# A change to a kernel

A Trainium2 kernel in raw Bass. Each change is traced through the code before it is run; then its result is given, and at the end why.

## The inputs

From the reference program:

~~~python
kernel_name = 'mk_xattn_ffn_d1_seqx_r4_8ee709'
~~~

The reference program's inputs, by name, type and shape:

~~~text
x: float32 [1, 2048, 256]
ctx_1024: float32 [1, 1601, 256]
mask_BxS2_ik0: int32 [1, 1601]
L0_xattn_Wq: float32 [256, 256]
L0_xattn_Wk: float32 [256, 256]
L0_xattn_Wv: float32 [256, 256]
L0_xattn_Wo: float32 [256, 256]
L0_xattn_Wg: float32 [256, 256]
L0_xattn_bg: float32 [256]
L0_ffn_gate_w: float32 [256, 8]
L0_ffn_w1: float32 [8, 256, 128]
L0_ffn_w2: float32 [8, 128, 256]
L0_ffn_w3: float32 [8, 256, 128]
~~~

## The kernel

This version passes the check below. Parts that the changes do not touch are left out, as marked.

~~~python
from contextlib import ExitStack
import numpy as np
import concourse.bass as bass
from concourse import mybir
F32 = mybir.dt.float32
BF16 = mybir.dt.bfloat16
F32R = mybir.dt.float32r
I32 = mybir.dt.int32
ALU = mybir.AluOpType
ACT = mybir.ActivationFunctionType
AX_X = mybir.AxisListType.X
P = 128
TOK, KEYS, D, H, DK = 2048, 1601, 256, 16, 16
E, HID = 8, 128
CH = 512
NC = TOK // CH
TPC = CH // P
NT = TOK // P
KT = (KEYS + P - 1) // P
KD = D // P
KP = 1602
G = H // 4
O_BANK = 7
ORDER = (1, 2, 3, 0)
POS = {c: p for p, c in enumerate(ORDER)}
NSLOT = 2
MASKED = -(2.0 ** 99)
FLOOR = -1.0e20
TINY = 1.0e-30
PASS = 1 / 2.4
READ_ACT, READ_DVE, SIGNAL, DRAIN = 50, 65, 30, 170
RELOAD, SWITCH, HOP, LOAD, PIECE = 107, 110, 2500, 9000, 3000
SPREAD = 0.6
AHEAD = 1000
TOLERANCE = 100
MOST = {"st": 3, "mx": 5}
PATIENCE = {"turn": 1000, "route": 3000, "project": 6000, "weights": 0, "feed": 4000}
EPS = 1e-5
VW = DK + 1
Y_BANKS = (5, 6)
Q_PARTS = (0, 0, 1)
HALF = P // 2
K_PARTS = (0, 1, 0)
HP = H // 2
GP = 2
ROW_MASK = len(Q_PARTS) * DK
ROW_MAX = HALF - 2
ROWS = HALF
KEYS_OF = ((0, 1), (2,), (3,), ())
FIRST_M = (1, 0, 0, 0)
FIRST_TILE = (0, 8, 12, KT, KT)
ARRIVE = {"x": 5500, "wk": 6800, "wq": 8000, "wv": 12000, "wg": 18000, "ctx": (6800, 8500, 20000, 22000)}
def key_tiles(c):
    return min(TPC * (c + 1), KT)
def key_rows(j):
    return min(P, KEYS - P * j)
def chunk_keys(c):
    return min(CH, KEYS - CH * c)
def unit_width(n, j):
    return CH - max(0, P * (j - TPC * ORDER[n // G]))
def max_pieces(n):
    c, out = ORDER[n // G], []
    for qt in range(TPC):
        i = TPC * c + qt
        seen = min(P * (i + 1), KEYS)
        spans = [(0, min(seen, CH))]
        if seen > CH:
            pieces = -(-(seen - CH) // CH)
            width = -(-(seen - CH) // (2 * pieces)) * 2
            spans += [(min(CH + width * k, seen - width), width) for k in range(pieces)]
        for slot, (k0, w) in enumerate(spans):
            for h in range(4):
                out.append((qt, h, k0, w, i < KT and k0 + w == seen, slot))
    return out
def early(e):
    return POS[e[3]] == 0 if e[1] == "q" else e[3] in KEYS_OF[0]
def fast(e):
    return early(e) and e[2] == 0
def on_dve(e):
    return e[0] == "norm" and e[1] == 0 and POS[e[2]] == 0
def projections(p):
    c = ORDER[p]
    norm = [("bn", 0, c), ("stat", 0, c), ("norm", 0, c)]
    turn = [("xT0", c, 0), ("xT0", c, 1)]
    gate = [("gate", c, 0), ("gate", c, 1)]
    values = [("v", t) for t in range(FIRST_TILE[p], FIRST_TILE[p + 1])]
    if p == 0:
        select = {(w, k): [("sel", w, k, pair) for pair in range(4)] for w, k in (("k", 0), ("k", 1), ("q", c))}
        return [*norm, ("kq", "k", 0, 0), ("kq", "k", 0, 1), *select["k", 0], *turn, *select["k", 1], ("kq", "q", 0, c),
                ("kq", "k", 1, 0), *select["q", c], ("kq", "k", 1, 1), ("kload", p), ("kq", "q", 1, c), ("qload", p), *values, *gate]
    steps = [*norm]
    for k in KEYS_OF[p]:
        steps += [("kq", "k", 0, k), ("kq", "k", 1, k), ("kload", p)]
    half = len(values) // 2
    return [*steps, *values[:half], *turn, ("kq", "q", 0, c), ("kq", "q", 1, c), ("qload", p), *values[half:], *gate, ("sigmoid", c)]
def router(c):
    return [("gT", c, 0), ("gT", c, 1), ("wo", c, 0), ("wo", c, 1), ("bn", 1, c), ("stat", 1, c),
            ("norm", 1, c), ("xT1", c, 0), ("xT1", c, 1), ("logits", c), ("rexp", c), ("rank0", c), ("rank1", c),
            ("rank", c), ("sT", c)]
# ... lines 100 to 115 left out
def finish(c):
    return [(kind, c, part) for part in range(2) for kind in ("yT", "out")]
def consumer(e):
    kind = e[0]
    if kind == "kq":
        return "dve" if early(e) else "act"
    if kind == "sel":
        return ("act", "dve")[e[3] % 2]
    if kind in ("v", "xT0", "st", "mT", "sT"):
        return "act"
    if kind in ("gT", "xT1"):
        return "act" if POS[e[1]] < NC - 1 else "dve"
    return "dve" if kind in ("gate", "mx", "oT", "wo", "logits", "a", "b", "yT") else None
def pe_time(e):
    kind = e[0]
    if kind == "kq":
        return 8 * PASS * (chunk_keys(e[3]) if e[1] == "k" else CH)
    if kind == "st":
        return PASS * unit_width(e[2], e[3]) + 25
    if kind == "mx":
        return PASS * max_pieces(e[1])[e[2]][3] + 25
    if kind == "pv":
        return 4 * PASS * unit_width(e[2], e[3]) + 60
    return {"sel": 460, "v": 860, "gate": 1720, "wo": 1720, "xT0": 450, "xT1": 450, "gT": 450, "oT": 450, "sT": 450, "mT": 230,
            "logits": 900, "a": 1380, "b": 1380, "y": 1400, "yT": 500}.get(kind, 0)
def read_time(e):
    kind, per = e[0], (1 / 1.2, READ_ACT) if consumer(e) == "act" else (1 / 0.96, READ_DVE)
    if kind == "kq":
        return (2 if consumer(e) == "act" else 1) * (per[0] * (chunk_keys(e[3]) if e[1] == "k" else CH) + per[1])
    if kind == "st":
        return per[0] * unit_width(e[2], e[3]) + per[1]
    if kind == "mx":
        return per[0] * max_pieces(e[1])[e[2]][3] + per[1]
    if kind in ("v", "logits"):
        return per[0] * D + per[1]
    return per[0] * CH + per[1] + (450 if kind == "oT" else 90 if kind in ("a", "b", "wo", "gate", "yT") else 0)
ALONE = {"bn": ("dve", 750), "stat": ("dve", 1350), "mred": ("dve", 170),
# ... lines 153 to 155 left out
THEN = {"stat": 1050, "mred": 1100, "mT": 2300, "xs": 2300, "ws": 2700, "h": 1200, "hl": 1200, "gm": 750, "norm": 2100}
def make_plan():
# ... lines 158 to 161 left out
    values = []
# ... lines 163 to 179 left out
    }
    total = sum(pe_time(("mx", n, k)) for n in range(NC * G) for k in range(pieces[n]))
    share = [sum(pe_time(("mx", n, k)) for n in range(G * p, G * (p + 1)) for k in range(pieces[n])) / total for p in range(NC)]
    due, before = {}, 0.0
    for p in range(2, NC):
        steps = projections(p)
        before += share[p - 2]
        for i, e in enumerate(steps):
            due[e] = before + share[p - 1] * SPREAD * i / len(steps)
    plan, places, done, others = [], {}, {}, {"pool": [(9500.0, -1, ("v_ones",))], "sp": []}
    lane, last, column, seen = [0.0, 0.0], 0.0, False, 0.0
    free = {"act": 0.0, "dve": 0.0, "pool": 0.0}
    bank_free, bank_user = [0.0] * 8, [None] * 8
    loaded, norm, stage_free, kq_count, kq_index = 0.0, None, [0.0, 0.0], 0, {}
    def all_st(n):
        return [("st", last_unit[n], n, key_tiles(ORDER[n // G]) - 1, h) for h in range(4)]
    def needs(e):
        kind = e[0]
        if kind in ("bn", "stat", "norm"):
# ... lines 199 to 247 left out
        if kind in ("logits", "rexp", "rank0", "rank1", "rank", "sT"):
# ... lines 249 to 263 left out
        if kind in ("a", "b"):
# ... lines 265 to 279 left out
    def arrival(e):
        kind = e[0]
        if kind == "bn" and not e[1]:
            return ARRIVE["x"] if POS[e[2]] == 0 else 20000
        if kind == "kq":
            return ARRIVE["ctx"][e[3]] if e[1] == "k" else ARRIVE["wq"]
        return {"v": ARRIVE["wv"], "gate": ARRIVE["wg"]}.get(kind, 0)
    def start(e):
# ... lines 288 to 291 left out
        at = max([done[d] for d in needs(e)], default=0.0)
        at = max(at, arrival(e))
# ... lines 294 to 296 left out
            return at
        if e[0] == "kq":
            at = max(at, stage_free[kq_count % 2] - pe_time(e))
        if e[0] in ("st", "mx"):
            at = max(at, lane[half(e)], last + 4)
        else:
            at = max(at, *lane)
        if consumer(e):
            at = max(at, min(bank_free[b] for b in banks(e)) + SIGNAL)
        if e[0] in MOST:
            most = MOST[e[0]] if "maxima" in streams else 6
            held = sorted((bank_free[b] for b in range(7) if bank_user[b] and bank_user[b][0] == e[0]), reverse=True)
            if len(held) >= most:
                at = max(at, held[most - 1] + SIGNAL)
        if column != (e[0] == "pv"):
            at += SWITCH
        return at
    def banks(e):
        return range(5) if feeding else range(7)
    def serve(engine, at, cost):
        free[engine] = max(free[engine], at) + cost
        return free[engine]
    def on_pool(e, at):
        begin = max(free["pool"], at)
        others["pool"].append((begin, len(plan), e))
        return serve("pool", at, THEN[e[0]])
    def on_sp(e, at):
        others["sp"].append((at, len(plan), e))
    def alone(e, at):
        nonlocal loaded
        kind = e[0]
        if kind in ALONE:
# ... lines 329 to 331 left out
        if kind in THEN:
            at = on_pool(e, at) + 60
        elif kind in ("kload", "qload"):
# ... lines 335 to 340 left out
        elif kind in ("prologue_end", "out"):
# ... lines 342 to 347 left out
        kind = e[0]
        if kind == "bn":
            norm = e[1:]
        elif kind in ("xT0", "xT1") and e[2] == 1:
# ... lines 352 to 357 left out
        idle = at > max(last, *lane) + 1
        end = at + pe_time(e) + (RELOAD if idle else 0)
        if kind in ("st", "mx"):
# ... lines 361 to 365 left out
        done[e] = end + DRAIN
        engine = consumer(e)
# ... lines 368 to 403 left out
    def deadline(name, e, at):
        if name == "maxima" and e[1] >= G * (NC - 1):
            return first_at[e] + 5000
        if name in ("scores", "maxima") and consumer(e) and e[0] != "mT":
            return free[consumer(e)] - pe_time(e) - DRAIN - (AHEAD if name == "scores" else 0)
        if name == "values" and e[0] == "pv":
            more = sum(len(g) for g in streams["scores"] if g[0][1] <= e[1] + 1) if "scores" in streams else 0
            return free["act"] + more * 476 - pe_time(e) - 400
        if name == "project" and loads_made < 4:
            return first_at[e] + 500
        return first_at[e] + PATIENCE.get(name, 0)
# ... lines 415 to 432 left out
        _, name, e, at = best
# ... lines 434 to 443 left out
def half(e):
    return (e[4] if e[0] == "st" else max_pieces(e[1])[e[2]][1]) % 2 if e[0] in ("st", "mx") else 0
def build(nc, x, ctx_t, mask, wq_t, wk_t, wv_t, wo_t, wg_t, bg, gate_w, w1, w2, w3, out):
    plan, units, places, others = make_plan()
    item_at = {}
    for engine in ("act", "dve"):
# ... lines 450 to 466 left out
    with ExitStack() as ctx:
        def sb(name, shape, dt, stack=ctx):
            return stack.enter_context(nc.sbuf_tensor(name, shape, dt))
        def sem(name):
            return ctx.enter_context(nc.semaphore(name))
        def scratch(name, shape, dt):
            return nc.dram_tensor(name, shape, dt, kind="Internal").ap()
# ... lines 474 to 481 left out
        vaug = sb("vaug", [P, KT * H * VW + 16], F32)
        kaug0 = sb("kaug0", [P, HP, CH], F32R)
        probs = sb("probs", [P, NSLOT, 4, CH], F32)
# ... lines 485 to 496 left out
        ident = sb("ident", [P, P], F32)
        eye_b = sb("eye_b", [P, 3, P], BF16)
        tri_b = sb("tri_b", [P, 3, P], BF16)
        lower = sb("lower", [P, E, E], F32)
# ... lines 501 to 509 left out
        minus_half = sb("minus_half", [P, TPC], F32)
# ... lines 511 to 539 left out
        h_lo = sb("h_lo", [P, 2, CH], F32R)
        words = probs[:, :, :, :].rearrange("p s h q -> p (s h q)")
        y_sb = words[:, 0:4 * CH].rearrange("p (s a q) -> p s a q", s=2, a=KD)
        idle_rows = qaug[:, 1, :, :].rearrange("p h q -> p (h q)")
        aug_rows = idle_rows[0:ROWS - ROW_MASK, 0:KP]
        ones_all = idle_rows[:, KP:KP + CH]
        sel = idle_rows[:, KP + CH:KP + 2 * CH].rearrange("p (s j) -> p s j", s=4)
        mark = idle_rows[:, KP + 2 * CH:KP + 2 * CH + 2 * P].rearrange("p (s j) -> p s j", s=2)
        mask_i = words[:, 0:KEYS].bitcast(I32)
        scale_bc = qaug[:, 0, :, :].bitcast(F32)
        vflat = vaug[:, 0:KT * H * VW].rearrange("p (t h w) -> p t h w", t=KT, h=H)
        ident_b = eye_b[:, 1, :]
        psum = {i: ctx.enter_context(nc.psum_tensor(f"bank{i}", [P, CH], F32)) for i in range(8)}
        def bank_of(e):
            return psum[places[e][0]]
        def keys_at(b, rows, hp, k0, w):
            side = kaug0[b:b + rows, hp, k0:k0 + w] if k0 < CH else kaug1[b:b + rows, hp, k0 - CH:k0 - CH + w]
            return side
        def made(e):
            return (act_full if consumer(e) == "act" else dve_full), item_at[e] + 1
        def taken(e):
            return (act_read if consumer(e) == "act" else dve_read), item_at[e] + 1
        ld = {k: sem(f"ld_{k}") for k in ("wk", "wq", "wv", "wg", "bg", "wo", "gw", "mask", "w1", "w3", "w2")}
        ld_ctx = [sem(f"ld_ctx{i}") for i in range(NC)]
        ld_x = [sem(f"ld_x{i}") for i in range(NC)]
        consts = sem("consts")
        aug_src = sem("aug_src")
        spot_ready = sem("spot_ready")
        sel_ready = sem("sel_ready")
        aug_k = sem("aug_k")
        aug_q = sem("aug_q")
        v_ones = sem("v_ones")
        pmax_set = sem("pmax_set")
        bias_ready = sem("bias_ready")
        act_full = sem("act_full")
        act_read = sem("act_read")
        dve_full = sem("dve_full")
        dve_read = sem("dve_read")
        hi_ready = sem("hi_ready")
        lo_ready = sem("lo_ready")
        parts_out = [sem(f"parts_out{i}") for i in range(2)]
        k_landed = [sem(f"k_landed{i}") for i in range(NC)]
        q_landed = [sem(f"q_landed{i}") for i in range(NC)]
        var_ready = sem("var_ready")
        rstd_ready = sem("rstd_ready")
# ... lines 585 to 611 left out
        def xn_user(i):
            second, c = next(k for k, at in norm_at.items() if at == i)
            return ("xT1" if second else "xT0", c, 1)
        def sel_dst(e):
            _, what, c, pair = e
            if what == "q":
                return qaug[:, 0, pair, :]
            return kaug0[:, pair, :] if c == 0 else kaug1[:, pair, CH * (c - 1):CH * c]
        def lower_part(engine, e):
            i, (_, what, m, c) = kq_at[e], e
            w = min(CH, KEYS - CH * c) if what == "k" else CH
            parts = stage[i % 2]
            engine.wait_ge(hi_ready, i + 1)
            if consumer(e) == "act":
                engine.wait_ge(*taken(e))
            left = rest[:, 0:w] if consumer(e) == "act" else bank_of(e)[:, 0:w]
            return engine.tensor_tensor(parts[:, 1, 0:w], left, parts[:, 0, 0:w], ALU.subtract)
        def lower_made(e):
            if consumer(e) == "dve":
                return taken(e)
            return lo_ready, sum(1 for other, i in kq_at.items() if consumer(other) == "act" and i <= kq_at[e])
        def parts_left(e):
            i = kq_at[e]
            return parts_out[i % 2], 16 * sum(1 for o, k in kq_at.items() if not fast(o) and k % 2 == i % 2 and k <= i)
        @block.sync
        def _(sp):
            def tiles(w):
                return w.rearrange("(a p) n -> p a n", p=P)
            def keys_in(c):
                k0, k1 = CH * c, min(CH * (c + 1), KEYS)
                sp.dma_start(ctx_sb[:, :, k0:k1], tiles(ctx_t)[:, :, k0:k1]).then_inc(ld_ctx[c], 16)
            def weights_in(name, dst, src):
                sp.dma_start(dst[:, :, :], tiles(src)).then_inc(ld[name], 16)
            def rows_in(c):
                xv = x.rearrange("(t p) d -> p t d", p=P)
                sp.dma_start(x_sb[:, TPC * c:TPC * (c + 1), :], xv[:, TPC * c:TPC * (c + 1), :]).then_inc(ld_x[c], 16)
            weights_in("wk", wk_sb, wk_t)
            keys_in(0)
            keys_in(1)
            sp.wait_ge(ld_ctx[0], 16)
            weights_in("wv", wv_sb, wv_t)
            sp.wait_ge(aug_src, 1)
            sp.wait_ge(bias_ready, 1)
            for half in range(2):
                b, above = HALF * half + ROW_MASK, HALF * (half + 1)
                for dst, k0, w in ((kaug0[b:above, 4:HP, :], 0, CH), (kaug1[b:above, 4:HP, :], CH, KP - CH),
                                   (kaug1[b:above, 0:4, CH:KP - CH], 2 * CH, KP - 2 * CH)):
                    sp.dma_start(dst.bitcast(F32), aug_rows[:, k0:k0 + w].bitcast(F32).unsqueeze(1).to_broadcast([above - b, 4, w])).then_inc(aug_k, 16)
            weights_in("wg", wg_sb, wg_t)
            keys_in(2)
            rows_in(ORDER[1])
            keys_in(3)
# ... lines 664 to 667 left out
            for e in others["sp"]:
                kind = e[0]
                if kind == "kq":
                    i, (_, what, m, c) = kq_at[e], e
                    w = min(CH, KEYS - CH * c) if what == "k" else CH
                    parts = k_parts if what == "k" else q_parts
                    sp.wait_ge(hi_ready, i + 1)
                    sp.wait_ge(*lower_made(e))
                    sp.dma_start(parts[:, P * m:P * (m + 1), CH * c:CH * c + w].rearrange("a p q -> p a q"),
                                 stage[i % 2][:, :, 0:w].bitcast(F32)).then_inc(parts_out[i % 2], 16)
                elif kind in ("kload", "qload"):
                    p, what = e[1], kind[0]
                    chunks = KEYS_OF[p] if what == "k" else (ORDER[p],)
                    for c in chunks:
                        for m in range(FIRST_M[p], 2):
                            sp.wait_ge(*parts_left(("kq", what, m, c)))
                    if what == "q" and p == 1:
                        sp.wait_ge(aug_k, 96)
                        sp.wait_ge(aug_q, 32)
                        sp.wait_ge(*made(last_sel))
                    if what == "q" and p < 2:
                        sp.wait_ge(*taken(("sel", "q", ORDER[0], 0)))
                        heads = 4 if p == 0 else HP
                        for half in range(2):
# ... lines 692 to 698 left out
                    for r in range(len(Q_PARTS)):
                        for half in range(2):
                            b = HALF * half + DK * r
                            for c in chunks:
# ... lines 703 to 710 left out
                                sp.dma_start(dst.bitcast(F32), src.rearrange("(h b d) q -> b d h q", b=2, d=DK)[half][:, hp0:HP]
                                             ).then_inc((k_landed if what == "k" else q_landed)[p], 16)
                elif kind == "prologue_end":
                    for engine in ("act", "dve"):
                        sp.wait_ge(*taken(early_of[engine]))
                    for s in range(2):
                        sp.wait_ge(*parts_left([o for o in kq_list if not fast(o) and kq_at[o] % 2 == s][-1]))
                    for part, name, src in ((0, "w1", w1), (1, "w3", w3)):
                        dst = w_sb[:, :, part, :].rearrange("p e (a h) -> p e a h", a=KD)
                        for a in range(KD):
                            sp.dma_start(dst[:, :, a, :], src[:, P * a:P * (a + 1), :].rearrange("e p h -> p e h")
                                         ).then_inc(ld[name], 16)
                    sp.dma_start(w_sb[:, :, 2, :], w2.rearrange("e h d -> h e d")).then_inc(ld["w2"], 16)
                elif kind == "sT":
                    c = e[1]
# ... lines 726 to 737 left out
                elif kind == "out":
                    _, c, part = e
                    t0 = TPC * c + 2 * part
                    sp.wait_ge(*taken(("yT", c, part)))
                    sp.dma_start(out.rearrange("(t p) d -> p t d", p=P)[:, t0:t0 + 2, :], x_sb[:, t0:t0 + 2, :]).then_inc(out_done, 16)
            sp.wait_ge(out_done, 32 * NC)
        @block.gpsimd
        def _(pool):
            def select(dst, src, pattern, base, mult, op, fill):
                return pool.affine_select(out=dst, in_=src, compare_op=op, fill=fill, base=base,
                                          pattern=pattern, channel_multiplier=mult)
            pool.memset(aug_rows.bitcast(F32), 1.0).then_inc(aug_src, 1)
            pool.memset(ones_all.bitcast(F32), 1.0).then_inc(aug_src, 1)
            pool.memset(ident[:, :], 0.0).then_inc(consts, 1)
            pool.memset(minus_half[:, :], -0.5).then_inc(consts, 1)
            pool.memset(sel[:, :, :].bitcast(F32), 0.0).then_inc(sel_ready, 1)
            pool.memset(mark[:, :, :].bitcast(F32), 0.0).then_inc(sel_ready, 1)
            pool.wait_ge(consts, 2)
            select(ident[:, :], ident[:, :], [[-1, P]], 0, 1, ALU.not_equal, 1.0).then_inc(consts, 1)
            marks = mark[:, :, :].bitcast(F32).rearrange("p a (b r) -> p a b r", b=2)
            pool.wait_ge(sel_ready, 2)
            pool.memset(marks[:, 0, :, ROW_MASK:ROW_MASK + 1], 1.0).then_inc(sel_ready, 1)
            pool.memset(marks[:, 1, :, ROW_MASK + 1:ROWS], 1.0).then_inc(sel_ready, 1)
            pool.wait_ge(spot_ready, 1)
            places_of = sel[:, :, :].rearrange("p s (b r d) -> p s b r d", b=2, r=HALF // DK)
            own = spot[:, :].rearrange("p (b d) -> p b d", b=2)
            for s, parts in ((0, K_PARTS), (2, Q_PARTS)):
                for part in range(2):
                    for r in (r for r in range(len(parts)) if parts[r] == part):
                        pool.tensor_copy(places_of[:, s + part, :, r, :], own).then_inc(sel_ready, 1)
            pool.memset(eye_b[:, :, :], 0.0).then_inc(consts, 1)
            pool.memset(tri_b[:, :, :], 0.0).then_inc(consts, 1)
            pool.memset(lower[:, :, :], 1.0).then_inc(consts, 1)
            pool.wait_ge(consts, 6)
            for i in range(3):
                select(eye_b[:, i, :], eye_b[:, i, :], [[-1, P]], HALF * (i - 1), 1, ALU.not_equal, 1.0).then_inc(consts, 1)
                select(tri_b[:, i, :], tri_b[:, i, :], [[-1, P]], HALF * (i - 1), 1, ALU.is_ge, MASKED).then_inc(consts, 1)
            select(lower[:, :, :], lower[:, :, :], [[1, E], [-1, E]], 0, 0, ALU.is_gt, 0.0).then_inc(consts, 1)
            norms = 0
            for e in others["pool"]:
                kind = e[0]
                if kind == "v_ones":
                    pool.memset(vaug[:, :], 1.0).then_inc(v_ones, 1)
                elif kind == "stat":
                    norms += 1
                    pool.wait_ge(var_ready, norms)
                    if norms > 1:
                        pool.wait_ge(xn_ready, norms - 1)
                    pool.tensor_tensor(rstd[:, :], var_e[:, :], minus_half[:, :], ALU.pow).then_inc(rstd_ready, 1)
                elif kind == "norm":
                    _, second, c = e
                    i = norm_at[(second, c)]
                    pool.wait_ge(rstd_ready, i + 1)
                    if i:
                        pool.wait_ge(*made(xn_user(i - 1)))
                    for t in range(TPC):
                        last = pool.tensor_scalar(xn_sb[:, t, :], x_sb[:, TPC * c + t, :], stat2[:, t, 0:1],
                                                  rstd[:, t:t + 1], ALU.subtract, ALU.mult)
                    last.then_inc(xn_ready, 1)
# ... lines 797 to 804 left out
                elif kind == "ws":
                    ex = e[1]
                    if ex == 0:
                        for name, times in (("w1", KD), ("w3", KD), ("w2", 1)):
                            pool.wait_ge(ld[name], 16 * times)
                        pool.wait_ge(*made(last_st[last_unit[keys_done]]))
                        pool.wait_ge(*made(last_mx[keys_done]))
# ... lines 812 to 814 left out
                elif kind == "h":
                    i = feed_at[e[1:]]
                    pool.wait_ge(silu_done, i + 1)
                    pool.wait_ge(*taken(("b", *e[1:])))
                    pool.tensor_tensor(v_sb[:, i % 2, :], u_sb[i % 2][:, :], v_sb[:, i % 2, :], ALU.mult).then_inc(h_ready, 1)
                elif kind == "hl":
                    i = feed_at[e[1:]]
                    pool.wait_ge(h_hi_ready, i + 1)
                    pool.tensor_tensor(h_lo[:, i % 2, :], v_sb[:, i % 2, :], h_hi[:, i % 2, :].bitcast(F32), ALU.subtract).then_inc(h_lo_ready, 1)
                elif kind == "mred":
# ... lines 825 to 828 left out
                    if n >= 2:
                        pool.wait_ge(*taken(("mT", n - 2)))
                    pool.tensor_scalar(nmax[:, s, :], rmax[:, s, :], FLOOR, -1.0, ALU.max, ALU.mult).then_inc(nm_step, 1)
                    pool.wait_ge(nm_step, 2 * n + 1)
                    pool.tensor_copy(nmax_b[:, s, :, :, 0, :], view).then_inc(nm_step, 1)
# ... lines 834 to 844 left out
                elif kind == "gm":
# ... lines 846 to 848 left out
                    view = att_sb[:, :, 64 * g:64 * (g + 1)]
                    pool.wait_ge(*taken(("oT", n)))
                    pool.wait_ge(gate_ready, p + 1)
                    pool.tensor_tensor(view, view,
                                       gate_sb[:, c, :].rearrange("p (t d) -> p t d", t=TPC)[:, :, 64 * g:64 * (g + 1)],
                                       ALU.mult).then_inc(gated, 1)
        @block.scalar
        def _(act):
# ... lines 857 to 859 left out
            for pair in range(4):
                act.dma_start(mask_i[32 * pair:32 * pair + 1, :], mask).then_inc(ld["mask"], 16)
            act.dma_start(wq_sb[:, :, :], wq_t.rearrange("(a p) n -> p a n", p=P)).then_inc(ld["wq"], 16)
            act.dma_start(bg_sb[:, :], bg.partition_broadcast(P)).then_inc(ld["bg"], 16)
            for e in plan:
# ... lines 865 to 912 left out
                elif kind == "sigmoid":
                    for c in ORDER[0:2] if POS[e[1]] == 1 else (e[1],):
                        act.wait_ge(*taken(("gate", c, 1)))
                        act.activation(gate_sb[:, c, :], gate_sb[:, c, :], ACT.Sigmoid).then_inc(gate_ready, 1)
                elif kind == "ocopy":
                    n = e[1]
                    act.wait_ge(pv_done, last_unit[n] + 1)
                    if n >= 1:
                        act.wait_ge(*made(("oT", n - 1)))
                    act.activation(o_sb[:, :], psum[O_BANK][:, :], ACT.Copy).then_inc(o_copied, 1)
                elif kind == "st":
                    _, u, n, j, h = e
# ... lines 925 to 950 left out
                elif kind == "xs":
                    c = e[1]
                    act.wait_ge(*taken(("xT1", c, 1)))
                    if POS[c] == 0:
                        act.wait_ge(*made(last_st[last_unit[keys_done]]))
# ... lines 956 to 965 left out
                elif kind == "ycopy":
# ... lines 967 to 971 left out
                    for a in range(KD):
                        act.activation(y_sb[:, POS[c] % 2, a, :], psum[Y_BANKS[a]][:, :], ACT.Copy).then_inc(y_copied, 1)
                elif kind == "hl":
                    _, c, ex = e
# ... lines 976 to 979 left out
                    act.activation(h_hi[:, i % 2, :], v_sb[:, i % 2, :], ACT.Copy).then_inc(h_hi_ready, 1)
        @block.vector
        def _(dve):
            steps = [0]
            def step(ins):
                ins.then_inc(dve_step, 1)
                steps[0] += 1
                dve.wait_ge(dve_step, steps[0])
            dve.memset(pmax[:, :, :, :, :], MASKED).then_inc(pmax_set, 1)
            dve.wait_ge(pmax_set, 1)
            dve.wait_ge(ld["mask"], 64)
            dve.wait_ge(aug_src, 2)
            for pair in range(4):
                row, w = 32 * pair, 2 * CH if pair else KEYS
                dve.tensor_scalar(idle_rows[row:row + 1, 0:w], mask_i[row:row + 1, 0:w], 0, MASKED,
                                  ALU.is_equal, ALU.mult).then_inc(bias_ready, 1)
            dve.wait_ge(consts, 3)
            dve.tensor_reduce(spot[:, :], ident[:, :].rearrange("p (a j) -> p j a", a=4), AX_X, ALU.add).then_inc(spot_ready, 1)
            norms = 0
            for e in plan:
                kind = e[0]
                if consumer(e) == "dve":
                    dve.wait_ge(*made(e))
                    bank = bank_of(e)
                if kind == "kq" and consumer(e) == "dve":
                    lower_part(dve, e).then_inc(dve_read, 1)
                elif kind == "sel" and consumer(e) == "dve":
                    dve.tensor_copy(sel_dst(e), bank[:, :]).then_inc(dve_read, 1)
                elif kind == "bn":
# ... lines 1009 to 1011 left out
                    else:
                        dve.wait_ge(*taken(("wo", c, 1)))
                    for t in (0, 1):
                        last = dve.bn_stats(stat6[:, t, :], x_sb[:, TPC * c + t, :])
# ... lines 1016 to 1025 left out
                    step(last)
                    dve.tensor_scalar(var_e[:, :], stat2[:, :, 1], EPS, None, ALU.add).then_inc(var_ready, 1)
                elif kind == "norm" and on_dve(e):
                    c = e[2]
                    dve.wait_ge(rstd_ready, 1)
                    for t in range(TPC):
                        last = dve.tensor_scalar(xn_sb[:, t, :], x_sb[:, TPC * c + t, :], stat2[:, t, 0:1],
                                                 rstd[:, t:t + 1], ALU.subtract, ALU.mult)
                    last.then_inc(xn_ready, 1)
                elif kind == "xT1" and consumer(e) == "dve":
                    _, c, half = e
                    dve.wait_ge(gated, G * (POS[c] + 1))
                    dst = gate_sb[:, c, :].rearrange("p (a t q) -> p t a q", a=KD, q=P)[:, 2 * half:2 * half + 2, :, :]
                    dve.tensor_copy(dst, bank[:, :].rearrange("p (t a q) -> p t a q", t=2, a=KD)).then_inc(dve_read, 1)
                elif kind == "gT" and consumer(e) == "dve":
                    _, c, half = e
                    dve.wait_ge(*made(("wo", ORDER[POS[c] - 1], 1)))
                    dst = att_t[:, :, :].rearrange("p a (t q) -> p t a q", q=P)[:, 2 * half:2 * half + 2, :, :]
                    dve.tensor_copy(dst, bank[:, :].rearrange("p (t a q) -> p t a q", t=2, a=KD)).then_inc(dve_read, 1)
                elif kind == "gate":
                    _, c, half = e
                    if (POS[c], half) == (0, 0):
                        dve.wait_ge(ld["bg"], 16)
                    dve.tensor_tensor(gate_sb[:, c, CH * half:CH * (half + 1)].rearrange("p (t d) -> p t d", t=2),
                                      bank[:, :].rearrange("p (t d) -> p t d", t=2),
                                      bg_sb[:, :].unsqueeze(1).to_broadcast([P, 2, D]), ALU.add).then_inc(dve_read, 1)
                elif kind == "mx":
                    _, n, k = e
                    qt, h, k0, w, _, slot = max_pieces(n)[k]
                    dve.tensor_reduce(pmax[:, n % 2, qt, h, slot:slot + 1], bank[:, 0:w], AX_X,
                                      ALU.max).then_inc(dve_read, 1)
                elif kind == "mred":
                    n = e[1]
# ... lines 1059 to 1061 left out
                    dve.tensor_reduce(rmax[:, n % 2, :], pmax[:, n % 2, :, :, :].rearrange("p t h k -> p (t h) k"), AX_X,
                                      ALU.max).then_inc(mx_reduced, 1)
                elif kind == "oT":
                    n = e[1]
# ... lines 1066 to 1069 left out
                    if g == 0 and p:
                        dve.wait_ge(*made(("gT", ORDER[p - 1], 1)))
                    dve.tensor_tensor(att_sb[:, :, 64 * g:64 * (g + 1)].rearrange("p t (h d) -> p t h d", h=4),
                                      view[:, :, :, 0:DK], rinv[:, :, :].unsqueeze(3).to_broadcast([P, TPC, 4, DK]),
                                      ALU.mult).then_inc(dve_read, 1)
                elif kind == "wo":
                    _, c, half = e
# ... lines 1077 to 1096 left out
                elif kind == "rank1":
                    c = e[1]
                    dve.wait_ge(*made(("wo", c, 1)))
                    four = [P, TPC, E, E]
                    other = r_prob[:, :, :].unsqueeze(2).to_broadcast(four)
                    own = r_prob[:, :, :].unsqueeze(3).to_broadcast(four)
                    dve.tensor_tensor(r_gt[:, :, :, :], other, own, ALU.is_gt).then_inc(dve_step, 1)
                    dve.tensor_tensor(r_eq[:, :, :, :], other, own, ALU.is_equal).then_inc(dve_step, 1)
                    steps[0] += 2
                    dve.wait_ge(dve_step, steps[0])
                elif kind == "rank":
                    c = e[1]
                    four = [P, TPC, E, E]
                    dve.wait_ge(consts, 13)
                    step(dve.tensor_tensor(r_eq[:, :, :, :], r_eq[:, :, :, :],
                                           lower[:, :, :].unsqueeze(1).to_broadcast(four), ALU.mult))
                    step(dve.tensor_tensor(r_gt[:, :, :, :], r_gt[:, :, :, :], r_eq[:, :, :, :], ALU.add))
                    step(dve.tensor_reduce(r_rank[:, :, :], r_gt[:, :, :, :], AX_X, ALU.add))
                    if POS[c]:
                        dve.wait_ge(*made(("sT", ORDER[POS[c] - 1])))
                    dve.scalar_tensor_tensor(out=scale_sb[:, :, :], in0=r_rank[:, :, :], scalar=1.5,
                                             in1=r_prob[:, :, :], op0=ALU.is_lt, op1=ALU.mult).then_inc(scale_ready, 1)
                elif kind == "a":
                    _, c, ex = e
                    i = feed_at[(c, ex)]
                    dve.wait_ge(s_landed[ex], 16 * (POS[c] + 1))
                    if i >= 2:
                        dve.wait_ge(h_ready, i - 1)
                    dve.tensor_tensor(u_sb[i % 2][:, :], bank[:, :], scale_bc[:, ex, :], ALU.mult).then_inc(dve_read, 1)
                elif kind == "b":
                    _, c, ex = e
                    i = feed_at[(c, ex)]
                    if i >= 2:
                        dve.wait_ge(h_lo_ready, i - 1)
                    dve.tensor_tensor(v_sb[:, i % 2, :], bank[:, :], scale_bc[:, ex, :], ALU.mult).then_inc(dve_read, 1)
                elif kind == "yT":
                    _, c, part = e
# ... lines 1134 to 1137 left out
        def _(pe):
            def make(e):
                was = places[e][1]
                if was:
                    pe.wait_ge(*taken(was))
                return bank_of(e)
            def contract(dst, lhs, rhs):
                for a in range(KD):
                    last = pe.matmul(dst, lhs(a), rhs(a), start=(a == 0), stop=(a == KD - 1))
                return last
            for e in plan:
                kind = e[0]
                if kind == "kq":
                    _, what, m, c = e
                    w = min(CH, KEYS - CH * c) if what == "k" else CH
                    if what == "k":
                        if c == 0:
                            pe.wait_ge(ld["wk"], 16)
                        pe.wait_ge(ld_ctx[c], 16)
                        wt, moving = wk_sb, ctx_sb[:, :, CH * c:CH * c + w]
                    else:
                        if POS[c] == 0:
                            pe.wait_ge(ld["wq"], 16)
                        pe.wait_ge(*taken(("xT0", c, 1)))
                        wt, moving = wq_sb, xn_t[:, :, :]
                    bank = make(e)
                    contract(bank[:, 0:w], lambda a: wt[:, a, P * m:P * (m + 1)],
                             lambda a: moving[:, a, :]).then_inc(made(e)[0], 1)
                elif kind == "sel":
                    _, what, c, pair = e
                    of = ("kq", what, 0, c)
                    i = kq_at[of]
                    if e == first_sel:
                        pe.wait_ge(sel_ready, 4 + len(K_PARTS) + len(Q_PARTS))
                        pe.wait_ge(bias_ready, 4)
                        pe.wait_ge(aug_src, 2)
                    if pair == 0:
                        pe.wait_ge(hi_ready, i + 1)
                        pe.wait_ge(*lower_made(of))
                    bank, rows, s = make(e)[:, :], slice(32 * pair, 32 * pair + 32), 0 if what == "k" else 2
                    for part in range(2):
                        pe.matmul(bank, sel[rows, s + part, :], stage[i % 2][rows, part, :], start=(part == 0), stop=False)
                    one = slice(32 * pair, 32 * pair + 1)
                    if what == "k":
                        pe.matmul(bank, mark[one, 0, :], idle_rows[one, CH * c:CH * (c + 1)], start=False, stop=False)
                    pe.matmul(bank, mark[one, 1 if what == "k" else 0, :], ones_all[one, :], start=False, stop=True).then_inc(made(e)[0], 1)
                elif kind == "v":
                    t = e[1]
                    r = key_rows(t)
                    if t == 0:
                        pe.wait_ge(ld["wv"], 16)
                    bank = make(e)
                    contract(bank[0:r, 0:D], lambda a: ctx_sb[:, a, P * t:P * t + r],
                             lambda a: wv_sb[:, a, :]).then_inc(act_full, 1)
                elif kind in ("xT0", "xT1"):
                    _, c, half = e
                    first = kind == "xT0"
                    if first and POS[c] == 0:
                        pe.wait_ge(consts, 3)
                    pe.wait_ge(xn_ready, norm_at[(0 if first else 1, c)] + 1)
                    bank = make(e)
# ... lines 1199 to 1203 left out
                elif kind == "gate":
                    _, c, half = e
                    if (POS[c], half) == (0, 0):
                        pe.wait_ge(ld["wg"], 16)
                    bank = make(e)
                    for t in range(2):
# ... lines 1210 to 1213 left out
                elif kind == "mx":
# ... lines 1215 to 1218 left out
                    if e == first_mx[n]:
                        if n == 0:
                            pe.wait_ge(consts, 13)
                            for engine in ("act", "dve"):
                                pe.wait_ge(*taken(sel_of[engine]))
# ... lines 1224 to 1372 left out
def kernel(x, ctx_1024, mask_BxS2_ik0, L0_xattn_Wq, L0_xattn_Wk, L0_xattn_Wv, L0_xattn_Wo, L0_xattn_Wg, L0_xattn_bg,
# ... lines 1374 to 1394 left out
    args = [nc.dram_tensor(k, a.shape, mybir.dt.from_np(a.dtype), kind="ExternalInput").ap() for k, a in arrays.items()]
    out = nc.dram_tensor("out", (TOK, D), F32, kind="ExternalOutput").ap()
# ... lines 1397 to 1400 left out
~~~

## The check

Each version is built for the chip and then run in the instruction-level simulator with its race detector on. The run must end, and the outputs must be finite and agree with the reference within bounds. A version can fail by a data race, a semaphore race, a deadlock, NaN or inf, wrong values, a read of memory that it has not written, or a refusal by the build. The simulator fills memory that was never written with NaN and refuses most reads of bytes that still belong to an earlier tile.

## Change 1, to the kernel above

~~~diff
--- before.py
+++ after.py
@@ -31,6 +31,7 @@
 READ_ACT, READ_DVE, SIGNAL, DRAIN = 50, 65, 30, 170
 RELOAD, SWITCH, HOP, LOAD, PIECE = 107, 110, 2500, 9000, 3000
 SPREAD = 0.6
+IDLE_PRODUCTS = 16
 AHEAD = 1000
 TOLERANCE = 100
 MOST = {"st": 3, "mx": 5}
@@ -86,8 +87,8 @@
     values = [("v", t) for t in range(FIRST_TILE[p], FIRST_TILE[p + 1])]
     if p == 0:
         select = {(w, k): [("sel", w, k, pair) for pair in range(4)] for w, k in (("k", 0), ("k", 1), ("q", c))}
-        return [*norm, ("kq", "k", 0, 0), ("kq", "k", 0, 1), *select["k", 0], *turn, *select["k", 1], ("kq", "q", 0, c),
-                ("kq", "k", 1, 0), *select["q", c], ("kq", "k", 1, 1), ("kload", p), ("kq", "q", 1, c), ("qload", p), *values, *gate]
+        return [*norm, ("kq", "k", 0, 0), *turn, ("kq", "k", 0, 1), *select["k", 0], ("kq", "q", 0, c), *select["k", 1],
+                *select["q", c], ("kq", "k", 1, 0), ("kq", "k", 1, 1), ("kload", p), ("kq", "q", 1, c), ("qload", p), *values, *gate]
     steps = [*norm]
     for k in KEYS_OF[p]:
         steps += [("kq", "k", 0, k), ("kq", "k", 1, k), ("kload", p)]
@@ -136,7 +137,7 @@
         return PASS * max_pieces(e[1])[e[2]][3] + 25
     if kind == "pv":
         return 4 * PASS * unit_width(e[2], e[3]) + 60
-    return {"sel": 460, "v": 860, "gate": 1720, "wo": 1720, "xT0": 450, "xT1": 450, "gT": 450, "oT": 450, "sT": 450, "mT": 230,
+    return {"sel": 230, "v": 860, "gate": 1720, "wo": 1720, "xT0": 450, "xT1": 450, "gT": 450, "oT": 450, "sT": 450, "mT": 230,
             "logits": 900, "a": 1380, "b": 1380, "y": 1400, "yT": 500}.get(kind, 0)
 def read_time(e):
     kind, per = e[0], (1 / 1.2, READ_ACT) if consumer(e) == "act" else (1 / 0.96, READ_DVE)
@@ -186,7 +187,7 @@
         before += share[p - 2]
         for i, e in enumerate(steps):
             due[e] = before + share[p - 1] * SPREAD * i / len(steps)
-    plan, places, done, others = [], {}, {}, {"pool": [(9500.0, -1, ("v_ones",))], "sp": []}
+    plan, places, done, others = [], {}, {}, {"pool": [], "sp": []}
     lane, last, column, seen = [0.0, 0.0], 0.0, False, 0.0
     free = {"act": 0.0, "dve": 0.0, "pool": 0.0}
     bank_free, bank_user = [0.0] * 8, [None] * 8
@@ -303,6 +304,8 @@
             at = max(at, *lane)
         if consumer(e):
             at = max(at, min(bank_free[b] for b in banks(e)) + SIGNAL)
+        if e[0] == "sel" and not e[3]:
+            at = max(at, sorted(bank_free[b] for b in banks(e))[3] + SIGNAL)
         if e[0] in MOST:
             most = MOST[e[0]] if "maxima" in streams else 6
             held = sorted((bank_free[b] for b in range(7) if bank_user[b] and bank_user[b][0] == e[0]), reverse=True)
@@ -546,6 +549,7 @@
         sel = idle_rows[:, KP + CH:KP + 2 * CH].rearrange("p (s j) -> p s j", s=4)
         mark = idle_rows[:, KP + 2 * CH:KP + 2 * CH + 2 * P].rearrange("p (s j) -> p s j", s=2)
         mask_i = words[:, 0:KEYS].bitcast(I32)
+        idle = probs[:, 1, 0, :]
         scale_bc = qaug[:, 0, :, :].bitcast(F32)
         vflat = vaug[:, 0:KT * H * VW].rearrange("p (t h w) -> p t h w", t=KT, h=H)
         ident_b = eye_b[:, 1, :]
@@ -571,6 +575,8 @@
         v_ones = sem("v_ones")
         pmax_set = sem("pmax_set")
         bias_ready = sem("bias_ready")
+        row_ready = sem("row_ready")
+        idle_set = sem("idle_set")
         act_full = sem("act_full")
         act_read = sem("act_read")
         dve_full = sem("dve_full")
@@ -651,7 +657,7 @@
             sp.wait_ge(ld_ctx[0], 16)
             weights_in("wv", wv_sb, wv_t)
             sp.wait_ge(aug_src, 1)
-            sp.wait_ge(bias_ready, 1)
+            sp.wait_ge(row_ready, 1)
             for half in range(2):
                 b, above = HALF * half + ROW_MASK, HALF * (half + 1)
                 for dst, k0, w in ((kaug0[b:above, 4:HP, :], 0, CH), (kaug1[b:above, 4:HP, :], CH, KP - CH),
@@ -746,14 +752,14 @@
             def select(dst, src, pattern, base, mult, op, fill):
                 return pool.affine_select(out=dst, in_=src, compare_op=op, fill=fill, base=base,
                                           pattern=pattern, channel_multiplier=mult)
+            pool.memset(ident[:, :], 0.0).then_inc(consts, 1)
+            pool.memset(minus_half[:, :], -0.5).then_inc(consts, 1)
+            pool.wait_ge(consts, 2)
+            select(ident[:, :], ident[:, :], [[-1, P]], 0, 1, ALU.not_equal, 1.0).then_inc(consts, 1)
             pool.memset(aug_rows.bitcast(F32), 1.0).then_inc(aug_src, 1)
             pool.memset(ones_all.bitcast(F32), 1.0).then_inc(aug_src, 1)
-            pool.memset(ident[:, :], 0.0).then_inc(consts, 1)
-            pool.memset(minus_half[:, :], -0.5).then_inc(consts, 1)
             pool.memset(sel[:, :, :].bitcast(F32), 0.0).then_inc(sel_ready, 1)
             pool.memset(mark[:, :, :].bitcast(F32), 0.0).then_inc(sel_ready, 1)
-            pool.wait_ge(consts, 2)
-            select(ident[:, :], ident[:, :], [[-1, P]], 0, 1, ALU.not_equal, 1.0).then_inc(consts, 1)
             marks = mark[:, :, :].bitcast(F32).rearrange("p a (b r) -> p a b r", b=2)
             pool.wait_ge(sel_ready, 2)
             pool.memset(marks[:, 0, :, ROW_MASK:ROW_MASK + 1], 1.0).then_inc(sel_ready, 1)
@@ -765,25 +771,36 @@
                 for part in range(2):
                     for r in (r for r in range(len(parts)) if parts[r] == part):
                         pool.tensor_copy(places_of[:, s + part, :, r, :], own).then_inc(sel_ready, 1)
-            pool.memset(eye_b[:, :, :], 0.0).then_inc(consts, 1)
-            pool.memset(tri_b[:, :, :], 0.0).then_inc(consts, 1)
-            pool.memset(lower[:, :, :], 1.0).then_inc(consts, 1)
-            pool.wait_ge(consts, 6)
-            for i in range(3):
-                select(eye_b[:, i, :], eye_b[:, i, :], [[-1, P]], HALF * (i - 1), 1, ALU.not_equal, 1.0).then_inc(consts, 1)
-                select(tri_b[:, i, :], tri_b[:, i, :], [[-1, P]], HALF * (i - 1), 1, ALU.is_ge, MASKED).then_inc(consts, 1)
-            select(lower[:, :, :], lower[:, :, :], [[1, E], [-1, E]], 0, 0, ALU.is_gt, 0.0).then_inc(consts, 1)
+            def later_constants():
+                pool.wait_ge(ld["mask"], 64)
+                for pair in (1, 2, 3):
+                    row = 32 * pair
+                    if pair == 1:
+                        pool.wait_ge(rstd_ready, 1)
+                    else:
+                        pool.wait_ge(bias_ready, pair - 1)
+                    pool.tensor_scalar(idle_rows[row:row + 1, 0:2 * CH], mask_i[row:row + 1, 0:2 * CH], 0, MASKED,
+                                       ALU.is_equal, ALU.mult).then_inc(bias_ready, 1)
+                pool.wait_ge(bias_ready, 3)
+                pool.memset(eye_b[:, :, :], 0.0).then_inc(consts, 1)
+                pool.memset(tri_b[:, :, :], 0.0).then_inc(consts, 1)
+                pool.memset(lower[:, :, :], 1.0).then_inc(consts, 1)
+                pool.wait_ge(consts, 6)
+                for i in range(3):
+                    select(eye_b[:, i, :], eye_b[:, i, :], [[-1, P]], HALF * (i - 1), 1, ALU.not_equal, 1.0).then_inc(consts, 1)
+                    select(tri_b[:, i, :], tri_b[:, i, :], [[-1, P]], HALF * (i - 1), 1, ALU.is_ge, MASKED).then_inc(consts, 1)
+                select(lower[:, :, :], lower[:, :, :], [[1, E], [-1, E]], 0, 0, ALU.is_gt, 0.0).then_inc(consts, 1)
             norms = 0
             for e in others["pool"]:
                 kind = e[0]
-                if kind == "v_ones":
-                    pool.memset(vaug[:, :], 1.0).then_inc(v_ones, 1)
-                elif kind == "stat":
+                if kind == "stat":
                     norms += 1
                     pool.wait_ge(var_ready, norms)
                     if norms > 1:
                         pool.wait_ge(xn_ready, norms - 1)
                     pool.tensor_tensor(rstd[:, :], var_e[:, :], minus_half[:, :], ALU.pow).then_inc(rstd_ready, 1)
+                    if norms == 1:
+                        later_constants()
                 elif kind == "norm":
                     _, second, c = e
                     i = norm_at[(second, c)]
@@ -986,15 +1003,11 @@
                 steps[0] += 1
                 dve.wait_ge(dve_step, steps[0])
             dve.memset(pmax[:, :, :, :, :], MASKED).then_inc(pmax_set, 1)
+            dve.memset(idle[:, :], 1.0).then_inc(idle_set, 1)
             dve.wait_ge(pmax_set, 1)
-            dve.wait_ge(ld["mask"], 64)
-            dve.wait_ge(aug_src, 2)
-            for pair in range(4):
-                row, w = 32 * pair, 2 * CH if pair else KEYS
-                dve.tensor_scalar(idle_rows[row:row + 1, 0:w], mask_i[row:row + 1, 0:w], 0, MASKED,
-                                  ALU.is_equal, ALU.mult).then_inc(bias_ready, 1)
             dve.wait_ge(consts, 3)
             dve.tensor_reduce(spot[:, :], ident[:, :].rearrange("p (a j) -> p j a", a=4), AX_X, ALU.add).then_inc(spot_ready, 1)
+            dve.memset(vaug[:, :], 1.0).then_inc(v_ones, 1)
             norms = 0
             for e in plan:
                 kind = e[0]
@@ -1032,6 +1045,9 @@
                         last = dve.tensor_scalar(xn_sb[:, t, :], x_sb[:, TPC * c + t, :], stat2[:, t, 0:1],
                                                  rstd[:, t:t + 1], ALU.subtract, ALU.mult)
                     last.then_inc(xn_ready, 1)
+                    dve.wait_ge(ld["mask"], 64)
+                    dve.wait_ge(aug_src, 1)
+                    dve.tensor_scalar(idle_rows[0:1, 0:KEYS], mask_i[0:1, :], 0, MASKED, ALU.is_equal, ALU.mult).then_inc(row_ready, 1)
                 elif kind == "xT1" and consumer(e) == "dve":
                     _, c, half = e
                     dve.wait_ge(gated, G * (POS[c] + 1))
@@ -1145,6 +1161,10 @@
                 for a in range(KD):
                     last = pe.matmul(dst, lhs(a), rhs(a), start=(a == 0), stop=(a == KD - 1))
                 return last
+            ones = idle.bitcast(BF16)
+            pe.wait_ge(idle_set, 1)
+            for _ in range(IDLE_PRODUCTS):
+                pe.matmul(psum[O_BANK][:, :], ones[:, 0:P], ones[:, 0:CH], start=True, stop=True)
             for e in plan:
                 kind = e[0]
                 if kind == "kq":
@@ -1169,18 +1189,27 @@
                     i = kq_at[of]
                     if e == first_sel:
                         pe.wait_ge(sel_ready, 4 + len(K_PARTS) + len(Q_PARTS))
-                        pe.wait_ge(bias_ready, 4)
+                        pe.wait_ge(row_ready, 1)
+                        pe.wait_ge(bias_ready, 3)
                         pe.wait_ge(aug_src, 2)
-                    if pair == 0:
-                        pe.wait_ge(hi_ready, i + 1)
-                        pe.wait_ge(*lower_made(of))
-                    bank, rows, s = make(e)[:, :], slice(32 * pair, 32 * pair + 32), 0 if what == "k" else 2
+                    if pair:
+                        continue
+                    pe.wait_ge(hi_ready, i + 1)
+                    pe.wait_ge(*lower_made(of))
+                    four = [("sel", what, c, k) for k in range(4)]
+                    bank = [make(o)[:, :] for o in four]
                     for part in range(2):
-                        pe.matmul(bank, sel[rows, s + part, :], stage[i % 2][rows, part, :], start=(part == 0), stop=False)
-                    one = slice(32 * pair, 32 * pair + 1)
+                        for k in range(4):
+                            rows = slice(32 * k, 32 * k + 32)
+                            pe.matmul(bank[k], sel[rows, (0 if what == "k" else 2) + part, :], stage[i % 2][rows, part, :],
+                                      start=(part == 0), stop=False)
                     if what == "k":
-                        pe.matmul(bank, mark[one, 0, :], idle_rows[one, CH * c:CH * (c + 1)], start=False, stop=False)
-                    pe.matmul(bank, mark[one, 1 if what == "k" else 0, :], ones_all[one, :], start=False, stop=True).then_inc(made(e)[0], 1)
+                        for k in range(4):
+                            one = slice(32 * k, 32 * k + 1)
+                            pe.matmul(bank[k], mark[one, 0, :], idle_rows[one, CH * c:CH * (c + 1)], start=False, stop=False)
+                    for k in range(4):
+                        one = slice(32 * k, 32 * k + 1)
+                        pe.matmul(bank[k], mark[one, 1 if what == "k" else 0, :], ones_all[one, :], start=False, stop=True).then_inc(made(four[k])[0], 1)
                 elif kind == "v":
                     t = e[1]
                     r = key_rows(t)
~~~

### Trace

1. The hunks in order:
   - `IDLE_PRODUCTS = 16`.
   - The p=0 step list is reordered.
   - Planned `sel` time goes from 460 to 230.
   - The Pool `v_ones` entry goes.
   - `start` asks for four free banks at `sel` pair 0.
   - `idle = probs[:, 1, 0, :]`, with new semaphores `row_ready` and `idle_set`.
   - SP waits on `row_ready` instead of `bias_ready`.
   - Pool makes `ident` first. `later_constants()` runs after the first `stat` and makes mask rows 32, 64, 96 plus `eye_b`, `tri_b`, `lower`.
   - DVE sets `idle` and `vaug`, and makes mask row 0 after its `norm`.
   - PE runs 16 products into bank 7, and issues four `sel` groups interleaved at pair 0.

2. `idle` bytes. `probs` flattens to 2*4*512 = 4096 words, and slot 1, head 0 is words 2048 to 2559. `mask_i` is words 0 to 1600, so the mask DMAs and the memset are disjoint. DVE writes 1.0 and increments `idle_set`; PE waits for 1. As bf16, fp32 1.0 is the pair 0 and 1.0, both finite. Operands are [128,128] and [128,512] bf16, and the output is 512 fp32, one bank. Can ACT overwrite `probs` slot 1 while these products read? ACT works on a score only after its `st` product, which is later on PE. The Trainium skill states that matmuls start and complete in program order, so that completion covers the idle products.

3. Bank 7. `banks` offers 0 to 6 only, so bank 7 belongs to `pv`. The idle products leave data and set bits there. Could `pv` accumulate on them? The `pv` lines are left out, but unit 1's `pv` already meets a bank left written by unit 0, so its group must clear or overwrite there. `ocopy` reads after `pv_done`, later on PE. Nothing reads the idle result.

4. `consts`. The two memsets give 2, the `ident` select gives 3, three memsets give 6, and 3*2+1 selects give 13. Those are the numbers in the waits. Can 3 be met by a later increment? The fourth comes after Pool's `spot_ready` wait, which comes after DVE has seen 3. So 3 means the identity. `minus_half` is covered by Pool's wait for 2 before `pow`.

5. Mask rows. `aug_rows` is partitions 0 to 64-48-1 = 15, columns 0 to 1601. Pool's rows 32, 64, 96, columns 0 to 1023, lie outside it, and outside `ones_all` (from 1602), `sel` (2114) and `mark` (2626). Pool waits for mask 64; pair 1 waits `rstd_ready` 1, pair 2 waits `bias_ready` 1, pair 3 waits 2, then 3. Each value is reached by exactly one chain. The operands are SBUF, int32 in and F32R out, which Pool also writes in `h_lo`; Pool already runs `tensor_scalar`.

6. Row 0. DVE waits mask 64 and `aug_src` 1. The first `aug_src` increment belongs to the `aug_rows` memset, the second to `ones_all`. Does 1 name the right one? Both come from one Pool queue, which the skill calls strict FIFO; the skill also warns that consecutive Pool instructions do not synchronise the cores. Completion of an instruction is a join over all eight cores and each core takes instructions in order, so the first completes no later than the second. SP then waits `row_ready` and copies rows 0 to 15. Column 1601 stays 1.0. PE waits `row_ready` 1, `bias_ready` 3 and `aug_src` 2, so all four mask rows and the ones are covered.

7. Reuse of mask bytes. Previously one engine read `mask_i`; now DVE and Pool do. ACT's first `probs` write follows an `st` product, and PE passed both waits at the first `sel`. Both readers are ordered. The `qload` with p=1 overwrites `idle_rows` after `aug_k` 96 and `made(last_sel)`, which follow the same waits.

8. Is there a cycle through `row_ready`? DVE needs x of `ORDER[0]`, `var_ready`, Pool's `pow`, the mask and `aug_src`. Pool's `pow` comes before `later_constants`; its earlier `spot_ready` comes from DVE before the plan. SP sits at `row_ready`, and below it are wg, chunks 2 and 3, and `rows_in(ORDER[1])`. The load of x for `ORDER[0]` is not in the printed SP lines above that wait; it may be in the left-out lines of ACT (857-859) or SP (664-667). `ARRIVE["x"]` = 5500, before `wk`, fits an early queue rather than the end of SP's. This cannot be fully closed. The SP `kq` transfers come later anyway.

9. Stage slots under the new order. kq k0 is i=0 (slot 0), k1 is i=1 (slot 1), q is i=2 (slot 0), k m=1 c=0 is i=3 (slot 1), k m=1 c=1 is i=4 (slot 0). PE has `sel` k0 before i=2, `sel` k1 and `sel` q before i=3 and i=4. Each slot's readers precede the product whose result refills it, so the refill, which needs that product, is ordered. `xT0` now precedes kq k1; it needs `xn_ready` 1 from DVE's norm, which needs no PE product. kq q waits for `xT0` half 1, earlier in the list.

10. Four `sel` groups at once. Counts: pairs 0, 2 go to ACT and 1, 3 to DVE; PE increments in order 0, 1, 2, 3, and the pairs are contiguous in the list. So `item_at` agrees. Could pair 3's previous bank user be pair 0, making PE wait for a copy of work not issued? `start` waits until the fourth smallest `bank_free` has passed. Pair 3 is planned about 690 ns after pair 0, while pair 0's bank is held at least 230+170+476 = 876 ns. Older free banks remain, so four distinct banks result; the placing lines are left out in part.

11. Accumulation. For k, two part products, the mask row for k, then the mark row. Part 0 starts the group; each bank keeps its own. All products into `bank[k]` use rows 32k onward, so one row tile per bank: the collision rule on different row tiles in one bank does not bite. `continue` skips only pairs 1 to 3; no increment is lost.

12. `v_ones`. DVE sets `vaug`, 13*16*17+16 = 3552 words, incrementing the same semaphore once. Its former Pool branch and plan entry leave together.

13. No fault is found in the printed lines. The riskiest new access is the four-bank `sel` interleave, closed by `sorted(bank_free[b] for b in banks(e))[3] + SIGNAL`; next is the SP wait on `row_ready`, resting on where x is loaded. The forecast is a pass, with a hang as the leading alternative.

Verdict before the run: it passes the check (chance of passing: 80 in 100).

### Result

The version passed the check. It also gave the right result on a Trainium2 chip.

## Why change 1 passed

A near version failed with a data race:

~~~text
RaceCondition: Serialization hazard (Pool instruction with Q7 core 2 reading SBUF partitions 32-47 then Pool instruction with Q7 core 0 reading SBUF partitions 32-47): the earlier instruction is Pool instruction #21 and engine Pool is only synchronized with Pool instructions through #12 when the current instruction issues; two Q7 cores both reading, or both writing, the same 16 SBUF partitions at the same time can corrupt data and hang the Pool engine (seen on trn2 hardware). Make the Pool engine wait for the earlier instruction's completion before it issues the current one.
Earlier instruction:
[cut]
~~~

From that version to this one:

~~~diff
--- before.py
+++ after.py
@@ -776,6 +776,11 @@
                 for pair in (1, 2, 3):
                     row = 32 * pair
+                    if pair == 1:
+                        pool.wait_ge(rstd_ready, 1)
+                    else:
+                        pool.wait_ge(bias_ready, pair - 1)
                     pool.tensor_scalar(idle_rows[row:row + 1, 0:2 * CH], mask_i[row:row + 1, 0:2 * CH], 0, MASKED,
                                        ALU.is_equal, ALU.mult).then_inc(bias_ready, 1)
+                pool.wait_ge(bias_ready, 3)
                 pool.memset(eye_b[:, :, :], 0.0).then_inc(consts, 1)
                 pool.memset(tri_b[:, :, :], 0.0).then_inc(consts, 1)
~~~

The easiest place to break is `later_constants()`, where mask rows 32, 64 and 96 move from DVE to Pool. In a Pool compute instruction the cores count from the operand's start partition, so core 0 serves the row at 32, while core 2 serves partitions 32-47 in an instruction starting at 0.

The rule comes from the message: two Q7 cores may not read, or write, the same 16 partitions at once without a completion wait. The Trainium skill adds that consecutive Pool instructions are no barrier between cores.

Just before the first mask row, Pool runs the `pow` over `var_e` and `minus_half` from partition 0. `pool.wait_ge(rstd_ready, 1)` makes Pool wait for it. The near version lacked that line. Its message names core 2 then core 0 reading 32-47; instruction #21 is likely that `pow`, synchronised only through #12, likely the `mark` memset (sixteenth and seventh Pool compute instructions, a gap of nine either way).

Afterwards `pool.wait_ge(bias_ready, 3)` guards the mirror case: the `eye_b` memset writes all partitions from 0 while row writes may be pending. The near run stopped earlier, so that failure is not run. The kernel before the change made these rows on DVE, with `mask_i` read there.

The trace in hindsight. The forecast was right, but the trace reached it without the decisive reason. Step 5 quoted the chain "pair 1 waits `rstd_ready` 1" and `bias_ready` up to 3, and treated it only as semaphore counting; it never asked which Q7 cores touch partitions 32-47. Step 6 cited the warning about Pool cores but applied it only to `aug_src`. Step 13 named the `sel` interleave as riskiest, while the near run failed in the mask rows.

Step 3 gives a wrong reason for a sound end: `ocopy` waits for `pv_done` to reach `last_unit[n] + 1`, and `all_st` ties `last_unit[n]` to the last key tile of `n`, so the units of one `n` build one output in bank 7, and unit 1 need not clear what unit 0 left. It is the first unit of the next `n` that must clear or overwrite. 

Step 8 left open where x for `ORDER[0]` is loaded, and step 10 rested partly on left-out placing lines; the run ended correctly, so neither the cycle nor the bank clash occurred. The lines that start a `pv` group are left out, so step 3 could not read them.

To carry over. When per-row work starting at partition 32, 64 or 96 moves to Pool, map each operand to Q7 cores from its start partition and check for a completion wait against neighbouring Pool instructions that start at 0, both before and after it.
